# A change to a kernel

A Trainium2 kernel in Tile. Each change is traced through the code before it is run; then its result is given, and at the end why.

## The kernel

This version passes the check below.

~~~python
from contextlib import ExitStack
from itertools import chain
import concourse.bass as bass
import concourse.tile as tile
from concourse import mybir
from concourse.masks import make_identity
from concourse._compat import with_exitstack
F32 = mybir.dt.float32
BF16 = mybir.dt.bfloat16
F16 = mybir.dt.float16
F32R = mybir.dt.float32r
AF = mybir.ActivationFunctionType
ALU = mybir.AluOpType
AX = mybir.AxisListType
LN_EPS = 1e-5
ATT_EPS = 1e-6
MIN_SCALE = 1e-12
BLK = 16
ONE = 2.0**-14
TO_512 = 2.0**32
SHORT = 1.0 - 2.0**-13
STEP = 2.0**12
DOWN = 1.0 - 3 * 2.0**-24
@with_exitstack
def kernel_body(
    ctx: ExitStack,
    tc: tile.TileContext,
    x: bass.AP,
    wq: bass.AP,
    bq: bass.AP,
    wk: bass.AP,
    bk: bass.AP,
    wv: bass.AP,
    bv: bass.AP,
    gamma: bass.AP,
    w_gate: bass.AP,
    w_up: bass.AP,
    w_down: bass.AP,
    out: bass.AP,
):
    nc = tc.nc
    B, C, L = x.shape
    FF = w_gate.shape[0]
    P = 128
    T = 2
    GT = T * P
    NG = C // GT
    N = B * NG
    KC = L // P
    NB = FF // 64
    HF = T * FF
    NIC = HF // P
    CB = P // BLK
    NS = NIC + T * L // P
    I32 = mybir.dt.int32
    U16 = mybir.dt.uint16
    ctx.enter_context(tc.manual_schedule())
    const = ctx.enter_context(tc.tile_pool(name="const", bufs=1))
    small = ctx.enter_context(tc.tile_pool(name="small", bufs=3))
    tok = ctx.enter_context(tc.tile_pool(name="tok", bufs=1))
    alg = ctx.enter_context(tc.tile_pool(name="alg", bufs=1))
    ps_tp = ctx.enter_context(tc.tile_pool(name="ps_tp", bufs=2, space=bass.MemoryType.PSUM))
    ps_gu = ctx.enter_context(tc.tile_pool(name="ps_gu", bufs=3, space=bass.MemoryType.PSUM))
    ps_od = ctx.enter_context(tc.tile_pool(name="ps_od", bufs=1, space=bass.MemoryType.PSUM))
    dram = ctx.enter_context(tc.tile_pool(name="dram", bufs=2, space=bass.MemoryType.DRAM))
    ps_at = ctx.enter_context(tc.tile_pool(name="ps_at", bufs=1, space=bass.MemoryType.PSUM))
    ps_gr = ctx.enter_context(tc.tile_pool(name="ps_gr", bufs=1, space=bass.MemoryType.PSUM))
    def group_of(t: bass.AP, n: int) -> bass.AP:
        b, g = divmod(n, NG)
        return t[b, g * GT : (g + 1) * GT, :].rearrange("(p t) d -> p t d", t=T)
    x_sb = {}
    def load_x(n: int):
        if n < N:
            xt = tok.tile([P, T, L], F32, tag="x", name=f"x_{n}", bufs=5)
            nc.sync.dma_start(xt, group_of(x, n))
            x_sb[n] = xt
    x_last = {}
    def reload_x(n: int, tag: str = "xl"):
        if 0 <= n < N:
            x_last[n] = tok.tile([P, T, L], F32, tag=tag, name=f"xl_{n}", bufs=2)
            nc.sync.dma_start(x_last[n], group_of(x, n))
    chunks = [(j0, min(4, NB - j0)) for j0 in range(0, NB, 4)]
    wgu_n = []
    load_x(0)
    for j0, nb in chunks:
        tag, bufs = ("h", 3) if len(wgu_n) < 2 else ("hqt", 1)
        w = tok.tile([P, HF], F32, tag=tag, name=f"wgu_n{j0}", bufs=bufs)
        rows = slice(j0 * 64, (j0 + nb) * 64)
        for p0, part, queue in ((0, w_gate, nc.sync if j0 else nc.scalar), (64, w_up, nc.sync)):
            queue.dma_start(
                w[p0 : p0 + 64, 0 : nb * L].rearrange("p (j k) -> p j k", k=L),
                part[rows, :].rearrange("(j p) k -> p j k", p=64),
            )
        wgu_n.append(w)
        load_x(len(wgu_n))
    wqk_n = const.tile([P, 2, KC, L], F32, tag="wqk_n", name="wqk_n")
    nc.sync.dma_start(wqk_n[:, 0], wq.rearrange("(t p) k -> p t k", p=P))
    nc.sync.dma_start(wqk_n[:, 1], wk.rearrange("(t p) k -> p t k", p=P))
    wv_sb = const.tile([P, KC, L + 2], F32, tag="wv", name="wv_sb")
    for i in range(2):
        o = i * (P + 1)
        nc.sync.dma_start(
            wv_sb[:, :, o : o + P], wv[:, i * P : (i + 1) * P].rearrange("(t p) k -> p t k", p=P)
        )
    bqk_col = const.tile([P, 2 * KC], F32, tag="bqk", name="bqk_col")
    nc.sync.dma_start(bqk_col[:, 0:KC], bq.rearrange("(c p) -> p c", p=P))
    nc.sync.dma_start(bqk_col[:, KC:], bk.rearrange("(c p) -> p c", p=P))
    nc.sync.dma_start(wv_sb[:, :, P], bv.rearrange("(c p) -> p c", p=P))
    gam = const.tile([P, 1], F32, tag="gam", name="gam")
    nc.sync.dma_start(gam, gamma.partition_broadcast(P))
    load_x(4)
    wd_n = tok.tile([P, NS * P], F32, tag="se", name="wd_n", bufs=2)[:, 0:HF]
    nc.sync.dma_start(
        wd_n.rearrange("p (t i) -> p t i", t=KC), w_down.rearrange("(t p) i -> p t i", p=P)
    )
    load_x(5)
    load_x(6)
    ident = const.tile([P, P], F32, tag="ident", name="ident")
    make_identity(nc, ident)
    ident16 = const.tile([P, P], BF16, tag="ident16", name="ident16")
    nc.scalar.copy(ident16, ident)
    nc.gpsimd.memset(wv_sb[:, :, L + 1 : L + 2], 1.0)
    xns = []
    for i in range(4):
        xn = const.tile([P, T, L + 1], F32, tag=f"xn{i}", name=f"xn{i}")
        nc.gpsimd.memset(xn[:, :, L : L + 1], 1.0)
        xns.append(xn)
    nc.scalar.activation(small.tile([P, 1], F32, tag="warm", name="warm"), ident[:, 0:1], AF.Silu)
    def largest(sc: bass.AP, src: bass.AP):
        nc.vector.tensor_reduce(
            sc, src.rearrange("p a (n k) -> p a n k", k=BLK), AX.X, ALU.max, apply_absolute_value=True
        )
    def inverse(sc: bass.AP, nm: str, turned=None) -> bass.AP:
        n = sc.shape[1]
        tag = "invw" if turned is None else "inv"
        inv = small.tile([P, NS * CB], F32, tag=tag, name=f"inv_{nm}", bufs=2)[:, 0:n]
        nc.vector.tensor_scalar(sc, sc, 1.0 / 6.0, MIN_SCALE, ALU.mult, ALU.max)
        if turned is None:
            nc.vector.reciprocal(inv, sc)
        else:
            nc.vector.reciprocal(inv.rearrange("p (g b) -> p g b", b=CB), turned)
        return inv
    def over(y: bass.AP, src: bass.AP, inv: bass.AP):
        a, n = src.shape[1], inv.shape[1]
        nc.vector.scalar_tensor_tensor(
            y.rearrange("p (a n k) -> p a n k", a=a, k=BLK),
            src.rearrange("p a (n k) -> p a n k", k=BLK),
            DOWN,
            inv.rearrange("p (a n) -> p a n", a=a).unsqueeze(3).to_broadcast([P, a, n // a, BLK]),
            ALU.mult,
            ALU.mult,
        )
    def scaled(src: bass.AP, y: bass.AP, nm: str, multiplier=nc.vector):
        a = src.shape[1]
        n = y.shape[1] // BLK
        sc = small.tile([P, NIC * CB], F32, tag="sch", name=f"sc_{nm}")[:, 0:n]
        largest(sc, src)
        inv = inverse(sc, nm)
        if multiplier is nc.vector:
            over(y, src, inv)
        else:
            nc.vector.tensor_scalar(inv, inv, DOWN, None, ALU.mult)
            multiplier.tensor_tensor(
                y.rearrange("p (a n k) -> p a n k", a=a, k=BLK),
                src.rearrange("p a (n k) -> p a n k", k=BLK),
                inv.rearrange("p (a n) -> p a n", a=a).unsqueeze(3).to_broadcast([P, a, n // a, BLK]),
                ALU.mult,
            )
        return sc, y, nm
    def short(y: bass.AP, nm: str):
        return short_part(grid_tile(y, nm), y, 0, y.shape[1])
    def grid_tile(y: bass.AP, nm: str):
        if nm[0] in "gd":
            t = tok.tile([P, NS * P], F32, tag="y", name=f"t_{nm}", bufs=1).bitcast(F16)
        else:
            t = tok.tile([P, NS * P], F16, tag="t", name=f"t_{nm}", bufs=2)
        return t[:, 0 : y.shape[1]]
    def short_part(t: bass.AP, y: bass.AP, lo: int, hi: int):
        upper = y.bitcast(BF16).rearrange("p (f two) -> p f two", two=2)[:, :, 1]
        nc.scalar.activation(t[:, lo:hi], upper[:, lo:hi], AF.Copy, scale=ONE * (1.0 + 2.0**-8))
        return t
    def on_grid(t: bass.AP, nm: str):
        q = t.bitcast(U16)
        nc.vector.tensor_scalar(q, q, TO_512, -TO_512, ALU.add, ALU.add)
        return t
    def rounded(state, t) -> bass.AP:
        sc, y, nm = state
        q = on_grid(t, nm)
        nc.vector.tensor_tensor(
            y.rearrange("p (n k) -> p n k", k=BLK),
            q.rearrange("p (n k) -> p n k", k=BLK),
            sc.unsqueeze(2).to_broadcast([P, sc.shape[1], BLK]),
            ALU.mult,
        )
        return y
    def inv_sqrt_first(v: bass.AP, nm: str):
        shape = list(v.shape)
        y = small.tile(shape, F32, tag=f"isq_y{shape}", name=f"isq_y_{nm}")
        r = small.tile(shape, F32, tag=f"isq_r{shape}", name=f"isq_r_{nm}")
        nc.vector.tensor_scalar(y.bitcast(I32), v.bitcast(I32), 1, None, ALU.logical_shift_right)
        nc.vector.tensor_scalar(
            y.bitcast(I32), y.bitcast(I32), -1.0, float(0x5F3759DF), ALU.mult, ALU.add
        )
        return y, r
    def inv_sqrt_steps(dst: bass.AP, v: bass.AP, y: bass.AP, r: bass.AP):
        for i in range(3):
            nc.gpsimd.tensor_tensor(r, y, y, ALU.mult)
            nc.gpsimd.tensor_tensor(r, r, v, ALU.mult)
            nc.gpsimd.tensor_scalar(r, r, -0.5, 1.5, ALU.mult, ALU.add)
            nc.gpsimd.tensor_tensor(y if i < 2 else dst, y, r, ALU.mult)
    def inv_sqrt(dst: bass.AP, v: bass.AP, nm: str):
        y, r = inv_sqrt_first(v, nm)
        for i in range(3):
            nc.vector.tensor_tensor(r, y, y, ALU.mult)
            nc.vector.scalar_tensor_tensor(r, r, -0.5, v, ALU.mult, ALU.mult)
            nc.vector.scalar_tensor_tensor(y if i < 2 else dst, r, 1.5, y, ALU.add, ALU.mult)
    stats, xnt, xqt, hs, gates = {}, {}, {}, {}, {}
    grams, whole, ready = {}, {}, {}
    def statistics(*ns: int):
        ns = [n for n in ns if n < N]
        if not ns:
            return
        K = T * len(ns)
        mv = small.tile([P, 3 * T, 2], F32, tag="mv", name=f"mv_{ns[0]}")[:, 0:K, :]
        st = small.tile([P, 3 * T, 6], F32, tag="bn", name=f"bn_{ns[0]}", bufs=2)[:, 0:K, :]
        for i, n in enumerate(ns):
            for t in range(T):
                nc.vector.bn_stats(st[:, i * T + t, :], x_sb[n][:, t, :])
        for i in range(K):
            nc.vector.bn_aggr(mv[:, i, :], st[:, i, :])
        ve = small.tile([P, 3 * T], F32, tag="ve", name=f"ve_{ns[0]}", bufs=2)[:, 0:K]
        nc.vector.tensor_scalar(ve, mv[:, :, 1], LN_EPS, None, ALU.add)
        return ns, mv, ve, inv_sqrt_first(ve, f"ln{ns[0]}")
    pair = {}
    def sums_of(n: int):
        if n >= N:
            return
        if n % 2:
            pair["ns"] = []
            for tag in ("total", "minus", "square"):
                pair[tag] = small.tile([P, 2 * T], F32, tag=tag, name=f"{tag}_{n}", bufs=2)
        i = len(pair["ns"]) * T
        pair["ns"].append(n)
        total, minus, square = (pair[tag][:, i : i + T] for tag in ("total", "minus", "square"))
        xn = xns[n % len(xns)]
        for t in range(T):
            nc.scalar.activation(xn[:, t, 0:L], x_sb[n][:, t, :], AF.Copy, accum_out=total[:, t : t + 1])
            yield
        nc.scalar.activation(minus, total, AF.Copy, scale=-1.0 / L)
        for t in range(T):
            nc.scalar.activation(
                xn[:, t, 0:L],
                x_sb[n][:, t, :],
                AF.Square,
                bias=minus[:, t : t + 1],
                accum_out=square[:, t : t + 1],
            )
            yield
    def deviation_steps():
        ns = pair["ns"]
        K = T * len(ns)
        minus, square = pair["minus"][:, 0:K], pair["square"][:, 0:K]
        v, y, r, rstd, shift = (
            small.tile([P, 2 * T], F32, tag=f"{tag}p", name=f"{tag}p_{ns[0]}")[:, 0:K]
            for tag in ("ve", "isq_y", "isq_r", "rstd", "shift")
        )
        nc.vector.tensor_scalar(v, square, 1.0 / L, LN_EPS, ALU.mult, ALU.add)
        yield
        nc.vector.tensor_scalar(y.bitcast(I32), v.bitcast(I32), 1, None, ALU.logical_shift_right)
        yield
        nc.vector.tensor_scalar(
            y.bitcast(I32), y.bitcast(I32), -1.0, float(0x5F3759DF), ALU.mult, ALU.add
        )
        yield
        for i in range(3):
            nc.vector.tensor_tensor(r, y, y, ALU.mult)
            yield
            nc.vector.scalar_tensor_tensor(r, r, -0.5, v, ALU.mult, ALU.mult)
            yield
            nc.vector.scalar_tensor_tensor(y if i < 2 else rstd, r, 1.5, y, ALU.add, ALU.mult)
            yield
        nc.vector.tensor_tensor(shift, minus, rstd, ALU.mult)
        for i, n in enumerate(ns):
            part = slice(i * T, (i + 1) * T)
            stats[n] = rstd[:, part], shift[:, part]
    def deviations(state):
        if state is None:
            return
        ns, mv, ve, first = state
        K = T * len(ns)
        rstd = small.tile([P, 3 * T], F32, tag="rstd", name=f"rstd_{ns[0]}")[:, 0:K]
        shift = small.tile([P, 3 * T], F32, tag="shift", name=f"shift_{ns[0]}")[:, 0:K]
        nc.gpsimd.tensor_scalar(shift, mv[:, :, 0], -1.0, None, ALU.mult)
        inv_sqrt_steps(rstd, ve, *first)
        nc.gpsimd.tensor_tensor(shift, shift, rstd, ALU.mult)
        for i, n in enumerate(ns):
            part = slice(i * T, (i + 1) * T)
            stats[n] = rstd[:, part], shift[:, part]
    def normalize(n: int):
        if n >= N:
            return
        rstd, shift = stats.pop(n)
        for t in range(T):
            nc.scalar.activation(
                xns[n % len(xns)][:, t, 0:L],
                x_sb[n][:, t, :],
                AF.Identity,
                scale=rstd[:, t : t + 1],
                bias=shift[:, t : t + 1],
            )
    def evict(dst: bass.AP, src: bass.AP):
        nc.scalar.copy(dst, src)
    def evict_over_one(dst: bass.AP, src: bass.AP):
        nc.scalar.activation(dst, src, AF.Copy, scale=1.0 / ONE)
    def gram_step(n: int):
        if n >= N:
            return
        b, g = divmod(n, NG)
        if g == 0:
            grams[b] = ps_gr.tile([P, 512], F32, tag="gram", name=f"gram_{b}")
        xn = xns[n % len(xns)]
        for t in range(T):
            for c, o in ((0, 0), (1, L + 1)):
                nc.tensor.matmul(
                    grams[b][:, o : o + L + 1 - c * P],
                    xn[:, t, c * P : (c + 1) * P],
                    xn[:, t, c * P : L + 1],
                    start=(g == 0 and t == 0 and c == 0),
                    stop=(g == NG - 1 and t == T - 1),
                    skip_group_check=True,
                )
    def turn_xn(n: int):
        if n >= N:
            return
        xn = xns[n % len(xns)]
        tp = ps_tp.tile([P, 512], F32, tag="tp", name=f"tp_xn{n}")
        for c in range(KC):
            for t in range(T):
                o = c * GT + t * P
                nc.tensor.transpose(tp[:, o : o + P], xn[:, t, c * P : (c + 1) * P], ident)
        xt = tok.tile([P, KC, GT], F32, tag="xnt", name=f"xnt_{n}", bufs=10)
        evict(xt.rearrange("p c t -> p (c t)"), tp)
        xnt[n] = xt
    def tokens(n: int) -> bass.AP:
        return xns[n % len(xns)][:, :, 0:L]
    def scale_x(n: int):
        y = tok.tile([P, T * L], F32, tag="f", name=f"y_x{n}", bufs=2)
        return scaled(tokens(n), y, f"x{n}")
    SPLIT = 5, 5, 6
    def turn_xq(n: int, xq: bass.AP):
        tp = ps_tp.tile([P, 512], F32, tag="tp", name=f"tp_xq{n}")
        for o in range(0, T * L, P):
            nc.tensor.transpose(tp[:, o : o + P], xq[:, o : o + P], ident)
        xq = tok.tile([P, T, KC, P], F32, tag=f"xq{n % 3}", name=f"xqt_{n}", bufs=2)
        evict_over_one(xq.rearrange("p t c k -> p (t c k)"), tp)
        xqt[n] = None, None, None, xq
    scales, there_sc, spread_sc, turned = {}, {}, {}, {}
    def scale_h(n: int, m: int = N):
        ng = NS if m < N else NIC
        scales[n] = small.tile([P, NS * CB], F32, tag="scs", name=f"scs_{n}", bufs=2)[:, 0 : ng * CB]
        sc = scales[n].rearrange("p (b g) -> p g b", b=CB)
        src = hs.pop(n).rearrange("p (t f) -> p t f", t=T)
        largest(sc[:, 0:NIC, :], src)
        if m < N:
            largest(sc[:, NIC:, :], tokens(m))
        inv = inverse(scales[n], f"h{n}", sc)
        y = tok.tile([P, NS * P], F32, tag="y", name=f"y_h{n}", bufs=1)[:, 0 : ng * P]
        over(y[:, 0:HF], src, inv[:, 0 : NIC * CB])
        if m < N:
            over(y[:, HF:], tokens(m), inv[:, NIC * CB :])
        return y
    def turn_scales(key):
        sc = scales.pop(key)
        n = sc.shape[1]
        tp = ps_tp.tile([P, 512], F32, tag="tp", name=f"tp_sc{key}")
        nc.tensor.transpose(tp[0:n, 0:P], sc, ident)
        st = small.tile([P, P], F32, tag="sct", name=f"sct_{key}", bufs=2)
        evict_over_one(st[0:n, :], tp[0:n, 0:P])
        there = dram.tile([NS * CB, P], F32, tag="there", name=f"there_{key}")
        nc.sync.dma_start(there[0:n, :], st[0:n, :])
        there_sc[key] = there, n
    def spread_scales(key, tag: str = "se"):
        there, n = there_sc.pop(key)
        most = NS * P if tag == "se" else HF
        se = tok.tile([P, most], F32, tag=tag, name=f"se_{key}", bufs=2 if tag == "se" else 3)[:, 0 : n * BLK]
        nc.sync.dma_start(
            se,
            there[0:n, :]
            .rearrange("(b g) t -> b (g t)", b=CB)
            .unsqueeze(1)
            .to_broadcast([CB, BLK, n * BLK]),
        )
        spread_sc[key] = se
    def turn_chunks(q: bass.AP, g0: int, g1: int, nm: str) -> bass.AP:
        tp = ps_tp.tile([P, 1024], BF16, tag="tp", name=f"tp_q{nm}_{g0}")
        for g in range(g0, g1):
            o = (g - g0) * P
            nc.tensor.transpose(tp[:, o : o + P], q[:, g * P : (g + 1) * P].bitcast(BF16), ident16)
        return tp[:, 0 : (g1 - g0) * P].bitcast(F16)
    def rescale_x(n: int, key: int):
        f = tok.tile([P, T * L], F32, tag="f", name=f"f_{n}", bufs=2)
        nc.vector.tensor_tensor(f, turn_chunks(turned[key], NIC, NS, f"x{n}"), spread_sc[key][:, HF:], ALU.mult)
        return f
    def part(n: int, i: int):
        return tok.tile([P, T * L], F32R, tag=f"xq{i}", name=f"xq{i}_{n}", bufs=2)
    def part_a(n: int, f: bass.AP):
        a = part(n, 0)
        nc.scalar.activation(a, f, AF.Copy, scale=SHORT)
        xqt[n] = [a]
    def part_b(n: int, f: bass.AP):
        b = part(n, 1)
        nc.vector.tensor_tensor(b, f, xqt[n][0].bitcast(F32), ALU.subtract)
        xqt[n].append(b)
    def part_m(n: int, f: bass.AP):
        a, b = xqt[n]
        m = part(n, 2)
        nc.vector.scalar_tensor_tensor(m, b.bitcast(F32), -STEP, a.bitcast(F32), ALU.mult, ALU.add)
        xqt[n] = [z.rearrange("p (t c k) -> p t c k", t=T, c=KC) for z in (a, b, m, f)]
    def rescale_h(n: int, tag: str = "hqt"):
        ht = tok.tile([P, HF], F32, tag=tag, name=f"hqt_{n}", bufs=1 if tag == "hqt" else 3)
        hqt[n] = ht.rearrange("p (g t) -> p g t", t=P)
        q = turned.pop(n)
        for g0, g1 in ((0, 8), (8, NIC)):
            cols = slice(g0 * P, g1 * P)
            nc.vector.tensor_tensor(
                ht[:, cols], turn_chunks(q, g0, g1, f"h{n}"), spread_sc[n][:, cols], ALU.mult
            )
        spread_sc.pop(n)
    def gu_begin(n: int, t: int, i: int):
        j0, nb = chunks[i]
        if n not in hs:
            hs[n] = tok.tile([P, HF], F32, tag="h", name=f"h_{n}", bufs=3)
        gu = ps_gu.tile([P, 512], F32, tag="gu", name=f"gu_{n}_{t}_{i}")
        split = n >= SPLIT[i]
        if not split:
            pairs = [(xqt[n][3][:, t, c, :], wp[i, c][:, 0 : nb * P]) for c in range(KC)]
        else:
            cols = slice(j0 * P, (j0 + nb) * P)
            pairs = [(xqt[n][k][:, t, c, :], wgu[k][:, c, cols]) for k in range(2) for c in range(KC)]
        for k, (x_k, w_k) in enumerate(pairs):
            nc.tensor.matmul(
                gu[:, : nb * P], x_k, w_k, start=(k == 0), stop=(k == len(pairs) - 1), skip_group_check=True
            )
        if split:
            nc.scalar.activation(gu[:, : nb * P], gu[:, : nb * P], AF.Copy, scale=1.0 + 1.0 / STEP)
        return n, t, i, gu
    def gu_end(state, direct: bool = False):
        n, t, i, gu = state
        j0, nb = chunks[i]
        if n >= SPLIT[i]:
            cols = slice(j0 * P, (j0 + nb) * P)
            for c in range(KC):
                nc.tensor.matmul(
                    gu[:, : nb * P],
                    xqt[n][2][:, t, c, :],
                    wgu[2][:, c, cols],
                    start=False,
                    stop=(c == KC - 1),
                    skip_group_check=True,
                )
        pair = gu[:, : nb * P].rearrange("p (j s f) -> p j s f", s=2, f=64)
        si = tok.tile([P, 4, 64], F32, tag="si", name=f"si_{n}_{t}_{i}", bufs=3)
        nc.scalar.activation(si[:, :nb, :], pair[:, :, 0, :], AF.Silu)
        o = t * FF + j0 * 64
        h = hs[n][:, o : o + nb * 64].rearrange("p (j f) -> p j f", f=64)
        if direct:
            return h, si[:, :nb, :], pair[:, :, 1, :]
        up = tok.tile([P, 4, 64], F32, tag="up", name=f"up_{n}_{t}_{i}", bufs=3)
        nc.scalar.copy(up[:, :nb, :], pair[:, :, 1, :])
        nc.gpsimd.tensor_tensor(h, si[:, :nb, :], up[:, :nb, :], ALU.mult)
    def times_up(state):
        if state is not None:
            nc.vector.tensor_tensor(*state, ALU.mult)
    def gate_up(n: int, t: int, i: int):
        gu_end(gu_begin(n, t, i))
    hqt, ods = {}, {}
    def down(n: int, part: int, parts: int = 2, banks=None):
        half = NIC // T
        t, i = divmod(part, parts)
        if n not in ods:
            ods[n] = ps_od.tile([P, T, L], F32, tag="od", name=f"dn_{n}")
        size = (half + 1) // parts
        for i in range(i * size, (i + 1) * size):
            nc.tensor.matmul(
                ods[n][:, t, :],
                hqt[n][:, t * half + i, :],
                wdt[:, t * (half + 1) + i, :],
                start=(i == 0),
                stop=(i == half),
            )
    def gate_of(n: int):
        gates[n] = tok.tile([P, T, L], F32, tag="gate", name=f"gate_{n}", bufs=6)
        nc.scalar.activation(gates[n], ods.pop(n), AF.Silu)
        hqt.pop(n)
    zero = alg.tile([P, 512], BF16, tag="zero", name="zero")
    nc.gpsimd.memset(zero, 0.0)
    opened = {}
    def open_bank(pool, tag: str):
        od = pool.tile([P, 512], F32, tag=tag, name=f"zero_{tag}")
        nc.tensor.matmul(od, zero[:, 0:P], zero, start=True, stop=True)
        opened[tag] = od
    def keep_busy(count: int):
        for _ in range(count):
            nc.tensor.matmul(opened["at"], zero[:, 0:P], zero, start=True, stop=True)
    def preset(n: int, pool=ps_at, tag: str = "at"):
        m_b = whole[n // NG][1]
        ready[n] = pool.tile([P, T, L], F32, tag=tag, name=f"at_{n}")
        nc.scalar.copy(ready[n], m_b.unsqueeze(1).to_broadcast([P, T, L]))
    def attend(n: int, t: int):
        M = whole[n // NG][0]
        for c in range(KC):
            nc.tensor.matmul(
                ready[n][:, t, :],
                xnt[n][:, c, t * P : (t + 1) * P],
                M[:, c, :],
                start=False,
                stop=(c == KC - 1),
                skip_group_check=True,
            )
    def gated(n: int, od):
        nc.vector.tensor_tensor(gates[n], gates[n], od, ALU.mult)
    def finish(n: int, adder):
        if n < 0:
            return
        gate = gates.pop(n)
        adder.tensor_tensor(gate, gate, x_last.pop(n), ALU.add)
        to_store.append((n, gate))
    to_store = []
    def store():
        while to_store:
            n, gate = to_store.pop()
            nc.sync.dma_start(group_of(out, n), gate)
    def spread_rows(dst: bass.AP, t: bass.AP, nm: str):
        ps = ps_tp.tile([P, 512], F32, tag="tp", name=f"pb_{nm}")
        for c in range(KC):
            nc.tensor.transpose(
                ps[:, c * P : (c + 1) * P], t[:, c : c + 1].to_broadcast([P, P]), ident
            )
        evict(dst, ps[:, 0:L])
    def attention(b: int):
        gram = grams[b]
        S = alg.tile([P, KC, L + 1], F32, tag="S", name=f"S_{b}")
        evict(S[:, 0, :], gram[:, 0 : L + 1])
        evict(S[:, 1, P : L + 1], gram[:, L + 1 : L + 2 + P])
        yield
        ps = ps_tp.tile([P, 512], F32, tag="tp", name=f"pS_{b}")
        nc.tensor.transpose(ps[:, 0:P], S[:, 0, P:L], ident)
        evict(S[:, 1, 0:P], ps[:, 0:P])
        u_b = alg.tile([P, L], F32, tag="row", name=f"ub_{b}", bufs=2)
        spread_rows(u_b, S[:, :, L], f"u{b}")
        yield
        n2 = small.tile([P, 2 * KC], F32, tag="n2", name=f"n2_{b}", bufs=1)
        ru = small.tile([P, 2 * KC], F32, tag="ru", name=f"ru_{b}", bufs=1)
        Q = alg.tile([P, KC, L], F32, tag="Q", name=f"Q_{b}")
        yield
        xs = []
        for i, (pool, tag) in enumerate(
            ((ps_od, "od"), (ps_gu, "gu"), (ps_tp, "tp"), (ps_tp, "tp"))
        ):
            ps = pool.tile([P, 512], F32, tag=tag, name=f"px_{b}_{i}")
            for k in range(KC):
                nc.tensor.matmul(
                    ps[:, 0 : L + 1],
                    wqkt[:, k, i * P : (i + 1) * P],
                    S[:, k, :],
                    start=(k == 0),
                    stop=(k == KC - 1),
                )
            xs.append(ps)
        yield
        for i, ps in enumerate(xs):
            s, t = divmod(i, KC)
            prod = alg.tile([P, L], F32, tag="G1", name=f"prod_{b}_{i}")
            nc.vector.scalar_tensor_tensor(
                prod,
                ps[:, 0:L],
                1.0,
                wqk_n[:, s, t, :],
                ALU.mult,
                ALU.mult,
                accum_out=n2[:, i : i + 1],
            )
            nc.vector.tensor_copy(ru[:, i : i + 1], ps[:, L : L + 1])
            if s == 0:
                nc.vector.scalar_tensor_tensor(
                    Q[:, t, :], u_b, bqk_col[:, i : i + 1], ps[:, 0:L], ALU.mult, ALU.add
                )
        r = small.tile([P, 2 * KC], F32, tag="r", name=f"r_{b}", bufs=1)
        nc.vector.tensor_tensor(r, ru, nb_col, ALU.add)
        nc.vector.tensor_tensor(ru, ru, r, ALU.add)
        nc.vector.tensor_tensor(ru, ru, bqk_col, ALU.mult)
        nc.vector.tensor_tensor(n2, n2, ru, ALU.add)
        inv = small.tile([P, 2 * KC], F32, tag="invn", name=f"inv_{b}", bufs=1)
        yield
        inv_sqrt(inv, n2, f"n{b}")
        nc.vector.tensor_tensor(r, r, inv, ALU.mult)
        yield
        for t in range(KC):
            nc.vector.tensor_scalar(Q[:, t, :], Q[:, t, :], inv[:, t : t + 1], None, ALU.mult)
        yield
        yield
        yield
        ps = ps_tp.tile([P, KC, L], F32, tag="tp", name=f"pq_{b}")
        for k in range(KC):
            for t in range(KC):
                nc.tensor.transpose(
                    ps[:, k, t * P : (t + 1) * P], Q[:, t, k * P : (k + 1) * P], ident
                )
        R = alg.tile([P, KC, L], F32, tag="S", name=f"R_{b}")
        evict(R, ps)
        yield
        r_b = alg.tile([P, L], F32, tag="row", name=f"rb_{b}", bufs=2)
        spread_rows(r_b, r[:, 0:KC], f"r{b}")
        ps = ps_tp.tile([P, KC, L], F32, tag="tp", name=f"pa_{b}")
        for c in range(KC):
            j = slice(L + c * P, L + (c + 1) * P)
            for k in range(KC):
                nc.tensor.matmul(
                    ps[:, c, :], wqkt[:, k, j], R[:, k, :], start=(k == 0), stop=(k == KC - 1)
                )
        yield
        G1 = alg.tile([P, KC, L], F32, tag="G1", name=f"G1_{b}")
        for c in range(KC):
            i = KC + c
            nc.vector.scalar_tensor_tensor(
                G1[:, c, :], r_b, bqk_col[:, i : i + 1], ps[:, c, :], ALU.mult, ALU.add
            )
            nc.vector.tensor_scalar(
                G1[:, c, :], G1[:, c, :], inv[:, i : i + 1], 1.0, ALU.mult, ALU.add
            )
        yield
        pts = []
        for t in range(KC):
            ps = ps_tp.tile([P, 512], F32, tag="tp", name=f"pm_{b}_{t}")
            for k in range(KC):
                nc.tensor.matmul(
                    ps[:, 0 : L + 2],
                    G1[:, k, t * P : (t + 1) * P],
                    wv_sb[:, k, :],
                    start=(k == 0),
                    stop=(k == KC - 1),
                )
            pts.append(ps)
        tg = small.tile([P, KC], F32, tag="tg", name=f"tg_{b}", bufs=1)
        for t, ps in enumerate(pts):
            nc.vector.scalar_tensor_tensor(
                tg[:, t : t + 1], r[:, t : t + 1], ATT_EPS, ps[:, L + 1 : L + 2], ALU.mult, ALU.add
            )
        nc.vector.reciprocal(tg, tg)
        nc.vector.tensor_scalar(tg, tg, gam, None, ALU.mult)
        MT = alg.tile([P, KC, L + 1], F32, tag="Q", name=f"MT_{b}")
        for t, ps in enumerate(pts):
            d = slice(t * (P + 1), t * (P + 1) + P)
            rest = slice(0, P + 1) if t else slice(P, L + 1)
            nc.vector.scalar_tensor_tensor(
                MT[:, t, d], ps[:, d], tg[:, t : t + 1], ident, ALU.mult, ALU.add
            )
            nc.vector.tensor_scalar(MT[:, t, rest], ps[:, rest], tg[:, t : t + 1], None, ALU.mult)
        yield
        yield
        ps = ps_tp.tile([P, KC, L], F32, tag="tp", name=f"pM_{b}")
        for k in range(KC):
            o = k * (P + 1)
            for t in range(KC):
                nc.tensor.transpose(ps[:, k, t * P : (t + 1) * P], MT[:, t, o : o + P], ident)
        M = alg.tile([P, KC, L], F32, tag="M", name=f"M_{b}", bufs=1)
        evict(M, ps)
        m_b = alg.tile([P, L], F32, tag="mrow", name=f"mb_{b}", bufs=1)
        spread_rows(m_b, MT[:, :, P], f"m{b}")
        whole[b] = M, m_b
    wgu = [const.tile([P, KC, NB * P], F32R, tag=f"wgu{i}", name=f"wgu{i}") for i in range(3)]
    wp = {}
    def scale_gu(i: int, multiplier):
        y = wgu_n[i][:, 0 : chunks[i][1] * L]
        return scaled(y.unsqueeze(1), y, f"gu{i}", multiplier)
    def turn_gu(i: int, wz):
        j0, nb = chunks[i]
        for c in range(KC):
            tp = ps_tp.tile([P, 512], F32, tag="tp", name=f"tp_gu{j0}_{c}")
            for j in range(nb):
                nc.tensor.transpose(
                    tp[:, j * P : (j + 1) * P], wz[:, j * L + c * P : j * L + (c + 1) * P], ident
                )
            wp[i, c] = tok.tile([P, 512], F32, tag="gate", name=f"wp_{i}_{c}", bufs=6)
            evict_over_one(wp[i, c][:, : nb * P], tp[:, : nb * P])
    def split_gu(i: int):
        j0, nb = chunks[i]
        cols = slice(j0 * P, (j0 + nb) * P)
        rest = [
            alg.tile([P, 512], F32, tag=tag, name=f"rest_{i}_{tag}", bufs=1)[:, 0 : nb * P] for tag in ("M", "G1")
        ]
        c_, d_, m_ = ([w[:, c, cols] for c in range(KC)] for w in wgu)
        for c in range(KC):
            nc.scalar.activation(c_[c], wp[i, c][:, 0 : nb * P], AF.Copy, scale=SHORT)
            nc.gpsimd.tensor_tensor(rest[c], wp[i, c][:, 0 : nb * P], c_[c].bitcast(F32), ALU.subtract)
        yield
        for c in range(KC):
            nc.scalar.activation(d_[c], rest[c], AF.Copy, scale=STEP)
            nc.gpsimd.tensor_tensor(rest[c], d_[c].bitcast(F32), c_[c].bitcast(F32), ALU.subtract)
        yield
        for c in range(KC):
            nc.scalar.activation(m_[c], rest[c], AF.Copy, scale=1.0 / STEP)
        yield
    wdt = const.tile([P, NIC + 1, L], F32, tag="wdt", name="wdt")
    def turn_d(wdz):
        half = NIC // T
        H = P // 2
        ends = small.tile([P, KC, P], F32, tag="ends", name="ends", bufs=1)
        w3 = wdz.rearrange("p (t f) -> p t f", t=KC)
        nc.scalar.copy(ends[:, :, 0:H], w3[:, :, FF - H : FF])
        nc.scalar.copy(ends[:, :, H:P], w3[:, :, 0:H])
        nc.gpsimd.memset(wdt[H:P, half, :], 0.0)
        nc.gpsimd.memset(wdt[0:H, half + 1, :], 0.0)
        for i in range(0, NIC - 1, 2):
            tp = ps_tp.tile([P, 512], F32, tag="tp", name=f"tp_d{i}")
            at = [i + k if i + k < half else i + k + 2 for k in range(2)]
            for k in range(2):
                f0 = at[k] * P if at[k] < half else (at[k] - half - 2) * P + H
                for t in range(KC):
                    nc.tensor.transpose(
                        tp[:, k * L + t * P : k * L + (t + 1) * P], w3[:, t, f0 : f0 + P], ident
                    )
            if at[1] == at[0] + 1:
                evict_over_one(wdt[:, at[0] : at[0] + 2, :].rearrange("p i n -> p (i n)"), tp)
            else:
                for k in range(2):
                    evict_over_one(wdt[:, at[k], :], tp[:, k * L : (k + 1) * L])
            yield
        tp = ps_tp.tile([P, 512], F32, tag="tp", name="tp_d")
        for t in range(KC):
            nc.tensor.transpose(tp[:, t * P : (t + 1) * P], ends[:, t, :], ident)
        evict_over_one(wdt[0:H, half, :], tp[0:H, 0:L])
        evict_over_one(wdt[H:P, half + 1, :], tp[H:P, 0:L])
        yield
    wqkt = const.tile([P, KC, 2 * L], F32, tag="wqkt", name="wqkt")
    def turn_qk():
        for c in range(KC):
            tp = ps_tp.tile([P, 512], F32, tag="tp", name=f"tp_qk{c}")
            for s in range(2):
                for t in range(KC):
                    o = s * L + t * P
                    nc.tensor.transpose(
                        tp[:, o : o + P], wqk_n[:, s, t, c * P : (c + 1) * P], ident
                    )
            evict(wqkt[:, c, :], tp)
    nb_col = const.tile([P, 2 * KC], F32, tag="nb", name="nb_col")
    def spread_biases():
        nc.gpsimd.tensor_scalar(nb_col, bqk_col, float(C), None, ALU.mult)
    def short_of(state):
        return short(state[1], state[2])
    def pieces(n: int, i: int):
        for t in range(T):
            gate_up(n, t, i)
    open_bank(ps_at, "at")
    deviations(statistics(0))
    w0 = scale_gu(0, nc.vector)
    normalize(0)
    tw = short_of(w0)
    moments = statistics(1)
    s_x = scale_x(0)
    deviations(moments)
    tx = short_of(s_x)
    gram_step(0)
    turn_xn(0)
    keep_busy(9)
    wz = rounded(w0, tw)
    normalize(1)
    xz = rounded(s_x, tx)
    turn_gu(0, wz)
    turn_xq(0, xz)
    w1 = scale_gu(1, nc.gpsimd)
    s_x = scale_x(1)
    moments = statistics(2)
    gate_up(0, 0, 0)
    tx = short_of(s_x)
    tw = short_of(w1)
    gate_up(0, 1, 0)
    deviations(moments)
    gram_step(1)
    turn_xn(1)
    keep_busy(5)
    turn_xq(1, rounded(s_x, tx))
    w2 = scale_gu(2, nc.gpsimd)
    pieces(1, 0)
    wz = rounded(w1, tw)
    normalize(2)
    tw = short_of(w2)
    turn_gu(1, wz)
    moments = statistics(3)
    s_x = scale_x(2)
    deviations(moments)
    tx = short_of(s_x)
    gram_step(2)
    turn_xn(2)
    pieces(0, 1)
    wz = rounded(w2, tw)
    normalize(3)
    pieces(1, 1)
    turn_xq(2, rounded(s_x, tx))
    s_x = scale_x(3)
    tx = short_of(s_x)
    moments = statistics(4, 5, 6)
    pieces(2, 0)
    gram_step(3)
    turn_xn(3)
    xz = rounded(s_x, tx)
    deviations(moments)
    turn_gu(2, wz)
    wd = scaled(wd_n.unsqueeze(1), wd_n, "d")
    pieces(2, 1)
    normalize(4)
    pieces(0, 2)
    td = short_of(wd)
    turn_xq(3, xz)
    s_x = scale_x(4)
    tx = short_of(s_x)
    pieces(1, 2)
    wdz = rounded(wd, td)
    turn_qk()
    wd_turns = turn_d(wdz)
    parts = split_gu(0)
    next(parts)
    pieces(2, 2)
    next(parts)
    load_x(7)
    load_x(8)
    load_x(9)
    y_h = scale_h(0)
    normalize(5)
    gate_up(3, 0, 0)
    next(wd_turns)
    next(wd_turns)
    gate_up(3, 1, 0)
    th = short(y_h, "h0")
    next(wd_turns)
    next(wd_turns)
    gram_step(4)
    turn_xn(4)
    for _ in wd_turns:
        pass
    turn_scales(0)
    spread_scales(0)
    turn_xq(4, rounded(s_x, tx))
    turned[0] = on_grid(th, "h0")
    next(parts)
    gate_up(3, 0, 1)
    gate_up(3, 1, 1)
    y_h = scale_h(1, 5)
    normalize(6)
    th = short(y_h, "h1")
    deviations(statistics(7, 8))
    spread_biases()
    gate_up(3, 0, 2)
    gate_up(3, 1, 2)
    gram_step(5)
    turn_xn(5)
    turn_scales(1)
    rescale_h(0)
    spread_scales(1)
    turned[1] = on_grid(th, "h1")
    def downs(n: int):
        for q in range(2 * T):
            down(n, q)
        gate_of(n)
    def attends(*ns: int):
        for i in ns:
            for t in range(T):
                attend(i, t)
    def close(f: int):
        gated(f, ready.pop(f))
        finish(f, nc.gpsimd)
    att = None
    def turn():
        if att:
            next(att, None)
    DIRECT = 0, 1, 2, 3
    late = []
    small_ones = iter(())
    def little(count: int = 1):
        for _ in range(count):
            next(small_ones, None)
    for s in range(3, N - 1):
        load_x(s + 7)
        reload_x(s - 7)
        f = s - 7
        more_x = s + 3 < N
        parts_x = 4 < s + 2 < N
        pairs = [(s + 1, t, i) for i in range(len(chunks)) for t in range(T)]
        for _ in parts:
            pass
        if s < 2 + len(chunks):
            parts = split_gu(s - 2)
            next(parts)
        turn()
        u0 = gu_begin(*pairs[0])
        if s % 2 and s > 3 and s + 4 < N:
            small_ones = deviation_steps()
        sums = sums_of(s + 6)
        for h in late:
            times_up(h)
        if parts_x and s > 3:
            xs = rescale_x(s + 2, s - 2)
        y_h = scale_h(s - 1, s + 3)
        little(3)
        th = grid_tile(y_h, f"h{s - 1}")
        def shorts():
            short_part(th, y_h, 0, FF)
            short_part(th, y_h, FF, HF)
            if more_x:
                short_part(th, y_h, HF, NS * P)
        gram_step(s + 3)
        if more_x and (s + 3) % NG == NG - 1:
            att = attention((s + 3) // NG)
        turn()
        if s > 3:
            down(s - 3, 0)
        u1 = gu_begin(*pairs[1])
        next(sums, None)
        h0 = gu_end(u0, s > 3 and 0 in DIRECT)
        next(sums, None)
        if s > 3:
            shorts()
        times_up(h0)
        if s > 3:
            down(s - 3, 1)
        if f > 0:
            close(f - 1)
        if s > 3:
            turn_scales(s - 1)
            spread_scales(s - 1)
        u2 = gu_begin(*pairs[2])
        if s == 3:
            h1 = gu_end(u1)
            shorts()
        little(3)
        if s > 3:
            h1 = gu_end(u1, 1 in DIRECT)
        if parts_x and s > 3:
            part_a(s + 2, xs)
        times_up(h1)
        little(2)
        turn()
        down(s - 3, 0 if s == 3 else 2)
        down(s - 3, 1 if s == 3 else 3)
        q = on_grid(th, f"h{s - 1}")
        little(20)
        turned[s - 1] = q
        if f >= 0:
            preset(f)
        u3 = gu_begin(*pairs[3])
        if s == 3:
            down(0, 2)
            down(0, 3)
            turn_scales(2)
            spread_scales(2)
        gate_of(s - 3)
        h2 = gu_end(u2, s > 3 and 2 in DIRECT)
        times_up(h2)
        if parts_x and s > 3:
            part_b(s + 2, xs)
            part_m(s + 2, xs)
        u4 = gu_begin(*pairs[4])
        h3 = gu_end(u3, s > 3 and 3 in DIRECT)
        if parts_x and s == 3:
            xs = rescale_x(s + 2, s - 2)
            part_a(s + 2, xs)
        times_up(h3)
        rescale_h(s - 2)
        if parts_x and s == 3:
            part_b(s + 2, xs)
            part_m(s + 2, xs)
        if f >= 0:
            attend(f, 0)
        next(parts, None)
        u5 = gu_begin(*pairs[5])
        h4 = gu_end(u4, s > 3 and 4 in DIRECT)
        normalize(s + 4)
        next(sums, None)
        next(sums, None)
        if f >= 0:
            attend(f, 1)
        h5 = gu_end(u5, s > 3 and 5 in DIRECT)
        late = h4, h5
        turn()
        turn_xn(s + 3)
        store()
        turn()
    n = N - 1
    f = n - 7
    banks = (ps_at, "at"), (ps_gr, "gram"), (ps_gu, "gu"), (ps_gu, "gu"), (ps_gu, "gu")
    for h in late:
        times_up(h)
    turn()
    for bank in banks[1:]:
        open_bank(*bank)
    close(f - 1)
    store()
    reload_x(f)
    reload_x(f + 1)
    reload_x(f + 2, "f")
    for i in range(f + 3, N):
        x_last[i] = x_sb[i]
    y_h = scale_h(n - 1)
    for i in range(5):
        preset(f + i, *banks[i])
    th = short(y_h, f"h{n - 1}")
    downs(n - 3)
    turn_scales(n - 1)
    attends(f)
    rescale_h(n - 2, tag="h")
    spread_scales(n - 1)
    turned[n - 1] = on_grid(th, f"h{n - 1}")
    downs(n - 2)
    y_h = scale_h(n)
    th = short(y_h, f"h{n}")
    close(f)
    store()
    attends(f + 1, f + 2)
    turn_scales(n)
    spread_scales(n, "h")
    turned[n] = on_grid(th, f"h{n}")
    attends(f + 3, f + 4)
    preset(f + 5, *banks[0])
    rescale_h(n - 1)
    close(f + 1)
    close(f + 2)
    close(f + 3)
    store()
    preset(f + 6, *banks[1])
    preset(f + 7, *banks[2])
    attends(f + 5)
    downs(n - 1)
    close(f + 4)
    store()
    attends(f + 6, f + 7)
    rescale_h(n, tag="h")
    close(f + 5)
    close(f + 6)
    store()
    gate = tok.tile([P, T, L], F32, tag="gate", name=f"gate_{n}", bufs=6)
    for t in range(T):
        for q in range(2):
            down(n, t * 2 + q)
        nc.scalar.activation(gate[:, t, :], ods[n][:, t, :], AF.Silu)
        nc.vector.tensor_tensor(gate[:, t, :], gate[:, t, :], ready[n][:, t, :], ALU.mult)
        nc.vector.tensor_tensor(gate[:, t, :], gate[:, t, :], x_last[n][:, t, :], ALU.add)
        nc.sync.dma_start(group_of(out, n)[:, t, :], gate[:, t, :])
_INS = [
    'L0_attn_x',
    'L0_attn_Wq',
    'L0_attn_bq',
    'L0_attn_Wk',
    'L0_attn_bk',
    'L0_attn_Wv',
    'L0_attn_bv',
    'L0_attn_gamma',
    'L0_ffn_w_gate',
    'L0_ffn_w_up',
    'L0_ffn_w_down',
]
_OUTS = [((4, 2048, 256), 'float32')]
def kernel(**inputs):
    import numpy as _np
    import concourse.bacc as _bacc
    import concourse.tile as _tile
    from concourse import mybir as _mybir
    from concourse.bass_utils import run_bass_kernel_spmd as _run
    nc = _bacc.Bacc("TRN2", target_bir_lowering=False, num_devices=1)
    arrays, args = {}, []
    for name in _INS:
        a = _np.ascontiguousarray(inputs[name])
        arrays[f"in_{name}_dram"] = a
        args.append(nc.dram_tensor(f"in_{name}_dram", a.shape, _mybir.dt.from_np(a.dtype), kind="ExternalInput").ap())
    for i, (shape, dtype) in enumerate(_OUTS):
        dt = _mybir.dt.from_np(_np.dtype(dtype))
        args.append(nc.dram_tensor(f"out_{i}_dram", shape, dt, kind="ExternalOutput").ap())
    with _tile.TileContext(nc) as tc:
        kernel_body(tc, *args)
    r = _run(nc, [arrays], core_ids=[0])
    got = tuple(r.results[0][f"out_{i}_dram"] for i in range(len(_OUTS)))
    return got[0]
~~~

## The check

Each version is built for the chip and then run in the instruction-level simulator with its race detector on. The run must end, and the outputs must be finite and agree with the reference within bounds. A version can fail by a data race, a semaphore race, a deadlock, NaN or inf, wrong values, a read of memory that it has not written, or a refusal by the build. The simulator fills memory that was never written with NaN and refuses most reads of bytes that still belong to an earlier tile. Tile gives a tile its slot at its first write; tiles of one tag take their slots in the order in which the code first writes them, while other ready work may be reordered; a deadlock over slots is found when the kernel is built.

## Change 1, to the kernel above

~~~diff
--- before.py
+++ after.py
@@ -474,20 +474,47 @@
     def gate_up(n: int, t: int, i: int):
         gu_end(gu_begin(n, t, i))
     hqt, ods = {}, {}
+    over_lower = {}
+    def part_middle(n: int, engine):
+        H = P // 2
+        middle = hqt[n][:, NIC // T, :]
+        both = tok.tile([P, T, P], F32R, tag="both", name=f"both_{n}", bufs=1)
+        sides = slice(0, H), slice(H, P)
+        for t in range(T):
+            nc.scalar.activation(both[sides[t], t, :], middle[sides[t], :], AF.Copy, scale=SHORT)
+        for t in range(T):
+            engine.tensor_tensor(
+                both[sides[1 - t], t, :],
+                middle[sides[t], :],
+                both[sides[t], t, :].bitcast(F32),
+                ALU.subtract,
+            )
+        over_lower[n] = both
     def down(n: int, part: int, parts: int = 2, banks=None):
         half = NIC // T
         t, i = divmod(part, parts)
         if n not in ods:
             ods[n] = ps_od.tile([P, T, L], F32, tag="od", name=f"dn_{n}")
         size = (half + 1) // parts
-        for i in range(i * size, (i + 1) * size):
+        for i in range(i * size, min((i + 1) * size, half)):
             nc.tensor.matmul(
                 ods[n][:, t, :],
-                hqt[n][:, t * half + i, :],
-                wdt[:, t * (half + 1) + i, :],
+                hqt[n][:, t * (half + 1) + i, :],
+                wdt[:, t * half + i, :],
                 start=(i == 0),
-                stop=(i == half),
-            )
+                stop=False,
+                skip_group_check=True,
+            )
+        if i == half - 1:
+            for k in range(2):
+                nc.tensor.matmul(
+                    ods[n][:, t, :],
+                    over_lower[n][:, t, :],
+                    wde[:, k, t, :],
+                    start=False,
+                    stop=(k == 1),
+                    skip_group_check=True,
+                )
     def gate_of(n: int):
         gates[n] = tok.tile([P, T, L], F32, tag="gate", name=f"gate_{n}", bufs=6)
         nc.scalar.activation(gates[n], ods.pop(n), AF.Silu)
@@ -546,9 +573,9 @@
         ps = ps_tp.tile([P, 512], F32, tag="tp", name=f"pS_{b}")
         nc.tensor.transpose(ps[:, 0:P], S[:, 0, P:L], ident)
         evict(S[:, 1, 0:P], ps[:, 0:P])
+        yield
         u_b = alg.tile([P, L], F32, tag="row", name=f"ub_{b}", bufs=2)
         spread_rows(u_b, S[:, :, L], f"u{b}")
-        yield
         n2 = small.tile([P, 2 * KC], F32, tag="n2", name=f"n2_{b}", bufs=1)
         ru = small.tile([P, 2 * KC], F32, tag="ru", name=f"ru_{b}", bufs=1)
         Q = alg.tile([P, KC, L], F32, tag="Q", name=f"Q_{b}")
@@ -701,36 +728,33 @@
         for c in range(KC):
             nc.scalar.activation(m_[c], rest[c], AF.Copy, scale=1.0 / STEP)
         yield
-    wdt = const.tile([P, NIC + 1, L], F32, tag="wdt", name="wdt")
+    wdt = const.tile([P, NIC - 1, L], F32, tag="wdt", name="wdt")
+    wde = const.tile([P, 2, T, L], F32R, tag="wde", name="wde")
     def turn_d(wdz):
         half = NIC // T
         H = P // 2
-        ends = small.tile([P, KC, P], F32, tag="ends", name="ends", bufs=1)
         w3 = wdz.rearrange("p (t f) -> p t f", t=KC)
-        nc.scalar.copy(ends[:, :, 0:H], w3[:, :, FF - H : FF])
-        nc.scalar.copy(ends[:, :, H:P], w3[:, :, 0:H])
-        nc.gpsimd.memset(wdt[H:P, half, :], 0.0)
-        nc.gpsimd.memset(wdt[0:H, half + 1, :], 0.0)
         for i in range(0, NIC - 1, 2):
             tp = ps_tp.tile([P, 512], F32, tag="tp", name=f"tp_d{i}")
-            at = [i + k if i + k < half else i + k + 2 for k in range(2)]
             for k in range(2):
-                f0 = at[k] * P if at[k] < half else (at[k] - half - 2) * P + H
+                f0 = (i + k) * P if i + k < half else (i + k - half) * P + H
                 for t in range(KC):
                     nc.tensor.transpose(
                         tp[:, k * L + t * P : k * L + (t + 1) * P], w3[:, t, f0 : f0 + P], ident
                     )
-            if at[1] == at[0] + 1:
-                evict_over_one(wdt[:, at[0] : at[0] + 2, :].rearrange("p i n -> p (i n)"), tp)
-            else:
-                for k in range(2):
-                    evict_over_one(wdt[:, at[k], :], tp[:, k * L : (k + 1) * L])
+            evict_over_one(wdt[:, i : i + 2, :].rearrange("p i n -> p (i n)"), tp)
             yield
         tp = ps_tp.tile([P, 512], F32, tag="tp", name="tp_d")
-        for t in range(KC):
-            nc.tensor.transpose(tp[:, t * P : (t + 1) * P], ends[:, t, :], ident)
-        evict_over_one(wdt[0:H, half, :], tp[0:H, 0:L])
-        evict_over_one(wdt[H:P, half + 1, :], tp[H:P, 0:L])
+        for k, f0 in enumerate((FF - H, 0)):
+            ends = small.tile([P, KC, P], F32, tag="ends", name=f"ends_{k}", bufs=1)
+            for o in (0, H):
+                nc.scalar.copy(ends[:, :, o : o + H], w3[:, :, f0 : f0 + H])
+            for t in range(KC):
+                nc.tensor.transpose(tp[:, k * L + t * P : k * L + (t + 1) * P], ends[:, t, :], ident)
+        all_ends = alg.tile([P, KC, L], F32, tag="G1", name="all_ends")
+        evict_over_one(all_ends.rearrange("p k n -> p (k n)"), tp)
+        nc.scalar.activation(wde[:, 0], all_ends, AF.Copy, scale=SHORT)
+        nc.gpsimd.tensor_tensor(wde[:, 1], all_ends, wde[:, 0].bitcast(F32), ALU.subtract)
         yield
     wqkt = const.tile([P, KC, 2 * L], F32, tag="wqkt", name="wqkt")
     def turn_qk():
@@ -856,6 +880,7 @@
     turn_xn(5)
     turn_scales(1)
     rescale_h(0)
+    part_middle(0, nc.gpsimd)
     spread_scales(1)
     turned[1] = on_grid(th, "h1")
     def downs(n: int):
@@ -966,6 +991,7 @@
             part_a(s + 2, xs)
         times_up(h3)
         rescale_h(s - 2)
+        part_middle(s - 2, nc.gpsimd)
         if parts_x and s == 3:
             part_b(s + 2, xs)
             part_m(s + 2, xs)
@@ -1008,6 +1034,7 @@
     turn_scales(n - 1)
     attends(f)
     rescale_h(n - 2, tag="h")
+    part_middle(n - 2, nc.vector)
     spread_scales(n - 1)
     turned[n - 1] = on_grid(th, f"h{n - 1}")
     downs(n - 2)
@@ -1022,6 +1049,7 @@
     attends(f + 3, f + 4)
     preset(f + 5, *banks[0])
     rescale_h(n - 1)
+    part_middle(n - 1, nc.vector)
     close(f + 1)
     close(f + 2)
     close(f + 3)
@@ -1034,6 +1062,7 @@
     store()
     attends(f + 6, f + 7)
     rescale_h(n, tag="h")
+    part_middle(n, nc.vector)
     close(f + 5)
     close(f + 6)
     store()
~~~

### Trace

1. The diff, hunk by hunk.
- `part_middle` and `over_lower`: a new tile `both` [128,2,128] F32R in pool `tok`, tag "both", bufs=1. ScalarE writes halves and a passed engine writes the other halves, across partitions 0:64 and 64:128.
- `down`: new indices into `hqt` and `wdt`, plus two F32R matmuls per `t` into the "od" bank from `over_lower` and `wde`.
- `attention`: one `yield` moves ahead of `u_b`.
- `wdt` shrinks from 12 to 10 rows of L; `wde` [128,2,2,256] F32R is new.
- `turn_d`: new chunk offsets, `ends` written twice (bufs=1), and a new tile `all_ends` [128,2,256] F32 in `alg`, tag "G1".
- Five calls of `part_middle`: one before the loop, one in the loop, three in the tail.

2. Sizes. SPLIT has three entries, and the straddling middle chunk makes NIC odd, so NIC=NB=11, FF=704, HF=1408, half=5 and NS=15. With x (4,2048,256), NG=8 and N=32.

3. `down`, indices. size=3. Part 0 runs i=0..2 and ends at 2, so no edge matmul follows. Part 1 runs range(3, min(6,5)) = 3,4 and ends at 4 = half-1, so the two edge matmuls follow. `hqt` index t*6+i gives 0..4 and 6..10; `wdt` index t*5+i gives 0..4 and 5..9. Hidden chunk 6 holds columns 768.., which are f=64.. of t=1. `turn_d` gives `wdt` row 5 the offset f0=(5-5)*128+64=64. These match.

4. The middle chunk. Columns 640..703 (partitions 0:64) belong to t=0, and 704..767 (64:128) to t=1. For t=0, `both[0:64,0]` is the short part a and `both[64:128,0]` is h-a; for t=1 the sides swap. `ends` repeats the same 64 columns in both halves, f0=640 for k=0 and 0 for k=1, so `all_ends[:,t]` carries the same weights on both partition halves. With `wde[:,0]`=c and `wde[:,1]`=d, the two matmuls add (a+b)c and (a+b)d. The split product is complete.

5. PSUM accumulation. Only i=0 of each `t` has `start=True`, as before. Does t=1's start hurt t=0's sum in the same 2 KiB bank? t=0 is complete before t=1 starts, since the parts run 0,1,2,3, and clearing bits leaves data intact, as the Trainium skill's PSUM page says. The edge matmuls have `start=False` on columns already written, so they add.

6. Operand rules. In `engine.tensor_tensor` both SBUF inputs start at the same partition, so the quadrant hang condition of the Trainium skill's VectorE page does not arise. GpSimd touches only SBUF here. Its output starts at another partition than its inputs; the Trainium skill does not say that such a shift is refused. `wde[:,0]` and `all_ends` both have shape [128,2,256].

7. Slot "both". `part_middle(0)` precedes the loop. At s=3 `down(0,0..3)` is issued before `part_middle(1)`; at s=15 `down(12,3)` comes before `part_middle(13)`; in the tail `downs(28)`, `downs(29)` and `downs(30)` each come before the next call. Every reader precedes the next first write.

8. Moved `yield`. The number of yields is unchanged, so the `xs` segment keeps its place. `u_b` still precedes its reader, two segments later, and its "tp" tile is not held across a yield.

9. Space, in bytes per partition after the change.
- const: 4096+2080+32+32+512+256+8320+33792+10240+4096+4096+32 = 67584.
- tok: x 10240, xl 4096, h 16896, hqt 5632, se 15360, y 7680, t 7680, si and up 6144, f 4096, xnt 20480, xq 12288, gate 12288, both 1024 = 123904.
- alg: 2080+2048+2080+2048+2048+1024+1024 = 12352.
- small: about 8256.

The sum is 212096, against about 208 KiB. It fits with about 700 bytes to spare on this count.

10. Tag "G1", bufs=1 in `alg`. Who else holds it when `all_ends` is first written? `split_gu` makes `rest` with tags ("M", "G1"), so `rest[1]` occupies the sole G1 slot. Its third stage reads it: `nc.scalar.activation(m_[c], rest[c], AF.Copy, scale=1.0 / STEP)`.

11. Order in the prologue. `wd_turns = turn_d(wdz)`, `parts = split_gu(0)`, `next(parts)` (stage 1 writes `rest[1]`), `pieces(2, 2)`, `next(parts)` (stage 2 rewrites it). Then come four `next(wd_turns)`, which run i=0,2,4,6. `for _ in wd_turns: pass` runs i=8 and then the last segment, which writes `all_ends` on ScalarE through `evict_over_one`. After that come `turn_scales(0)`, `spread_scales(0)`, `turn_xq(4, ...)`, `on_grid`, and only then the third `next(parts)`, stage 3.

12. Consequence. `all_ends` needs the slot at its ScalarE write. The slot is released after the last accessor of `rest[1]`, the stage-3 activation, which is also on ScalarE and later in the code. ScalarE is strict FIFO on the Trainium skill's page, so with the code's order the write waits for an instruction queued behind it.

13. Could the scheduler lift the stage-3 activation ahead? It needs only `rest[1]` from GpSimd, so it would be ready. But the body enters `tc.manual_schedule()`, whose name points to the written order being kept, though its definition is not printed. The other G1 uses keep that order: at s=5 `for _ in parts: pass` drains `split_gu(2)` before the `turn()` that first writes `prod`. The old `turn_d` used no `alg` tile, so this overlap is new.

14. `ends` with bufs=1 is written twice, but the k=0 transposes are issued before the k=1 copies. That closes.

15. Weighing. The arithmetic, indices, "both" slot and space hold on the printed lines. The new `all_ends` in tag "G1" falls inside the life of `rest[1]` from `split_gu(0)`, and both the waiting write and the releasing read lie on ScalarE in the wrong order. The forecast is a slot deadlock found at build. It would pass only if the schedule moves the stage-3 activation forward; the next risk after that is the thin space margin.

Verdict before the run: it deadlocks (chance of passing: 14 in 100).

### Result

The version deadlocked.

~~~text
DeadlockException: Deadlock detected!
Tile all_ends_787 (needed by I-788, InstActivation from kernel.py::314) is waiting for a slot of tag 'G1' of pool 'alg' (bufs=1); all of that tag's slots are held by rest_0_G1_676.
Tile tp_xq4_801 (needed by I-802, InstMatmult from kernel.py::353) is waiting for a slot of tag 'tp' of pool 'ps_tp' (bufs=2); all of that tag's slots are held by tp_d_776, tp_sc0_791.
If the tiles on a line above must be live at the same time, raise bufs= for their tag or give some of them another tag.
  line 1106, in kernel: with _tile.TileContext(nc) as tc:
~~~

## Trying a fix

Step 12 found it: I-788 is the first write of all_ends_787, and rest_0_G1_676 keeps the one G1 slot until the third next(parts). The second line follows: tp_d_776 and tp_sc0_791 await ScalarE evictions at or behind I-788, so tp_xq4_801 gets no bank.

~~~diff
--- before.py
+++ after.py
@@ -752,5 +752,5 @@
             for t in range(KC):
                 nc.tensor.transpose(tp[:, k * L + t * P : k * L + (t + 1) * P], ends[:, t, :], ident)
-        all_ends = alg.tile([P, KC, L], F32, tag="G1", name="all_ends")
+        all_ends = alg.tile([P, KC, L], F32, tag="Q", name="all_ends")
         evict_over_one(all_ends.rearrange("p k n -> p (k n)"), tp)
         nc.scalar.activation(wde[:, 0], all_ends, AF.Copy, scale=SHORT)
~~~

Tag Q has no holder in the prologue: attention first writes it after s=4, when both readers of all_ends have long been issued. Its slot already spans 2080 bytes, so 2048 more need no space. The tp evictions can then proceed. What remains is what the deadlock hid: the F32R outputs of GpSimd, the partition shift in part_middle and the accuracy of the split edges. A pass is likelier than not. Chance of passing: 82 in 100.

The patched version passed the check.

The patched version passed, so the slot cycle is gone; it was not run on a chip. The patch cures the fault for the check: `all_ends` leaves the tag that `rest[1]` holds, and nothing of the change or of its overlap with `split_gu(0)` is given up. Tag `S`, also 2080 bytes and first written by `attention` at s=4, would be another place by the printed lines, though no run tried it.

## Why change 1 failed

The deciding rule comes from the message and the tile calls: a tag with bufs=1 serves one tile until its last accessor has run, so under `tc.manual_schedule()`, which keeps the written order, a next tile whose first write is coded ahead of that accessor on the same engine waits for ever. Before the change, `turn_d` wrote no tile of `alg`, and `prod` and `G1` took their turn only after `for _ in parts:` had drained `split_gu`.

On a chip. The build stops while the instructions are being ordered, so no program exists and nothing reaches a chip.

The trace in hindsight. Steps 10 to 12 decided it and hold: the tag shared with `rest[1]`, the order of `next(parts)` against `wd_turns`, and both instructions on ScalarE.

The sums of step 9 recount to 67584, 123904, 12352 and 8256, in all 212096, about 700 bytes below about 212,800. Step 2 takes NB=11 and FF=704 from three chunks and an odd NIC, which would also allow 9; the first kernel's `size = (half + 1) // parts` with `stop=(i == half)` reaches its last chunk only for an odd `half`, which leaves 11. The weight shapes are not printed.

Step 13 guessed from the name `manual_schedule()` that the written order is kept; the message shows that stage 3 was not lifted ahead. The patched version keeps the partition-shifted output of step 6 and the thin margin of step 9, and its pass settles both for this check. The trace did not foresee the `tp` line, which is a consequence of the same cycle.

To carry over. When a new tile borrows a bufs=1 tag, for example in code interleaved with a generator, list which accessors of the tag's holder are coded before the new tile's first write. Check that each of the others can run while that write waits; where `tc.manual_schedule()` keeps the written order, one that stands behind the write on the same engine cannot.
